# A change to a kernel

A Trainium2 kernel in Tile. Each change is traced through the code before it is run; then its result is given, and at the end why.

## The reference

~~~python
import numpy as np
import jax
import jax.numpy as jnp
def _softmax(x, axis=-1):
    return jax.nn.softmax(x, axis=axis)
def _gelu(x):
    return jax.nn.gelu(x, approximate=True)
def _silu(x):
    return jax.nn.silu(x)
def _sigmoid(x):
    return jax.nn.sigmoid(x)
def _layernorm(x, axis=-1, eps=1e-05):
    m = jnp.mean(x, axis=axis, keepdims=True)
    v = jnp.var(x, axis=axis, keepdims=True)
    return (x - m) / jnp.sqrt(v + eps)
def _scatter_add(tgt, idx, src, axis=0):
    return tgt.at[idx].add(src)
def _segment_sum(src, seg, n):
    return jax.ops.segment_sum(src, seg, n)
kernel_name = 'mk_gnn_preln_d1_gnn_r8_06bf6d'
def setup_inputs(seed: int=0):
    np.random.seed(seed)
    _w = jnp.asarray
    def _rec_inputs():
        import jax
        import jax.numpy as jnp
        _gk = jax.random.key(seed)
        x = -0.0003713 + 1 * jax.random.normal(jax.random.fold_in(_gk, 1), (12500, 256), jnp.float32)
        _s = jax.random.randint(jax.random.fold_in(_gk, 2), (100000,), 0, 12500, jnp.int32)
        _d = jax.random.randint(jax.random.fold_in(_gk, 3), (100000,), 0, 12500, jnp.int32)
        _loop = jnp.arange(12500, dtype=jnp.int32)
        src = jnp.concatenate([_s, _d, _loop])
        dst = jnp.concatenate([_d, _s, _loop])
        _o = jnp.argsort(dst, stable=True)
        src = src[_o]
        dst = dst[_o]
        edge_type_8 = jax.random.randint(jax.random.fold_in(_gk, 12), (212500,), 0, 8, jnp.int32)
        return (x, src, dst, edge_type_8)
    x, src, dst, edge_type_8 = _rec_inputs()
    def _L0_gnn_setup():
        import jax, jax.numpy as jnp
        import numpy as np
        N_NODES = 6250
        N_EDGES = 100000
        IN_FEAT = 256
        OUT_FEAT = 256
        NUM_RELS = 8
        ALPHA = 0.5
        key = jax.random.key(seed)
        k1, k2, k3, k4, k5, k6 = jax.random.split(key, 6)
        x = jax.random.normal(k1, (N_NODES, IN_FEAT), dtype=jnp.float32)
        edge_index = jax.random.randint(k2, (2, N_EDGES), 0, N_NODES, dtype=jnp.int64)
        edge_type = jax.random.randint(k3, (N_EDGES,), 0, NUM_RELS, dtype=jnp.int64)
        gain = float(np.sqrt(2.0))
        lim_w = gain * float(np.sqrt(6.0 / (IN_FEAT + OUT_FEAT)))
        weight = jax.random.uniform(k4, (NUM_RELS, IN_FEAT, OUT_FEAT), dtype=jnp.float32, minval=-lim_w, maxval=lim_w)
        loop_weight = jax.random.uniform(k5, (IN_FEAT, OUT_FEAT), dtype=jnp.float32, minval=-lim_w, maxval=lim_w)
        h_bias = jnp.zeros((OUT_FEAT,), dtype=jnp.float32)
        return {'edge_index': edge_index, 'x': x, 'edge_type': edge_type, 'weight': weight, 'h_bias': h_bias, 'loop_weight': loop_weight}
    _L0_gnn_all = _L0_gnn_setup()
    _L0_gnn_in = {k: v for k, v in _L0_gnn_all.items() if k in ('weight', 'h_bias', 'loop_weight')}
    del _L0_gnn_all
    return {'x': x, 'src': src, 'dst': dst, 'edge_type_8': edge_type_8, 'L0_gnn_weight': _L0_gnn_in['weight'], 'L0_gnn_h_bias': _L0_gnn_in['h_bias'], 'L0_gnn_loop_weight': _L0_gnn_in['loop_weight']}
def reference(x, src, dst, edge_type_8, L0_gnn_weight, L0_gnn_h_bias, L0_gnn_loop_weight):
    import jax
    import jax.numpy as jnp
    def _L0_gnn_ref(edge_index, x, edge_type, weight, h_bias, loop_weight):
        import jax, jax.numpy as jnp
        import numpy as np
        N_NODES = 6250
        N_EDGES = 100000
        IN_FEAT = 256
        OUT_FEAT = 256
        NUM_RELS = 8
        ALPHA = 0.5
        num_nodes = x.shape[0]
        src, dst = (edge_index[0], edge_index[1])
        hx = jnp.einsum('ni,rio->rno', x, weight)
        msg = hx[edge_type, src]
        agg = jax.ops.segment_sum(msg, dst, num_segments=num_nodes)
        node_repr = agg * jnp.asarray(ALPHA, x.dtype) ** 0.5
        node_repr = node_repr + h_bias
        loop_message = x @ loop_weight
        node_repr = node_repr + loop_message * jnp.asarray(1.0 - ALPHA, x.dtype) ** 0.5
        return node_repr
    edge_index = jnp.stack([src, dst])
    h = jnp.maximum(_layernorm(x, axis=-1), 0.0)
    x = x + _L0_gnn_ref(edge_index, h, edge_type_8, L0_gnn_weight, L0_gnn_h_bias, L0_gnn_loop_weight)
    return x
_drawn_inputs = setup_inputs
def setup_inputs(seed=0):
    import zlib
    import numpy as np
    out = dict(_drawn_inputs(seed))
    spreads = {'L0_gnn_h_bias': (0.0, 0.31)}
    factors = {}
    for name, (base, spread) in spreads.items():
        noise = np.random.default_rng([zlib.crc32(name.encode()), seed]).standard_normal(out[name].shape)
        drawn = base * np.exp(spread * noise) if base else spread * noise
        out[name] = jnp.asarray(drawn.astype(out[name].dtype))
    for name, factor in factors.items():
        out[name] = (out[name] * factor).astype(out[name].dtype)
    return out
~~~

## The kernel

This version passes the check below. Parts that the changes do not touch are left out, as marked.

~~~python
import dataclasses
from contextlib import ExitStack
import concourse.bass as bass
import concourse.tile as tile
from concourse import mybir
from concourse.masks import make_identity, make_lower_triangular
from concourse._compat import with_exitstack
F32 = mybir.dt.float32
BF16 = mybir.dt.bfloat16
I32 = mybir.dt.int32
AF = mybir.ActivationFunctionType
ALU = mybir.AluOpType
AX = mybir.AxisListType
PSUM = bass.MemoryType.PSUM
DRAM = bass.MemoryType.DRAM
SYNC_DEP = mybir.DependencyInfo(mybir.DependencyClass.Sync, mybir.DependencyReason.DATA)
DVE = mybir.EngineType.DVE
P = 128
SP = mybir.EngineType.SP
EPS = 1e-5
ALPHA = 0.5
XG = 4
EDGES = 267
LASTS = 22
WIN = 22
REACH = ((0, 22), (4, 18))
GROUP = 128
SLOTS = 6
CLEARED = 3
RING = GROUP * SLOTS
MSGS = 60
AHEAD = 58
QUAD = 4
LEAD = 8
PAIR = 2
LAG = 1
DELAY = 6
REST = 3
BATCH = 4
ROWS = 6
FIRST = 4
SINGLE = 64
FETCH = 3
SOURCES = 16
LATE = 8
PREP = 184
STEP = 2
OPS = 3
REGS = 16
class Plan:
    def __init__(self, N, E):
        U = PAIR * P
        first = P * U
        self.NU = NU = -(-E // U) if E <= first else P + -(-(E - first) // EDGES)
        self.EU = E - (NU - 1) * U if E <= first else E - first - (NU - P - 1) * EDGES
        self.NT = NU * PAIR - (1 if self.EU <= P else 0)
        self.rate = N / E * EDGES
        s = 6.5 * (E / 4) ** 0.5 + EDGES
        lines = [(U, 0), (EDGES, first - P * EDGES)]
        last = (1.1 * EDGES, 1.1 * (first - P * EDGES) - 0.1 * E - 1.5 * EDGES + s)
        self.low = [(a * N / E, (b - s) * N / E) for a, b in [*lines, last]]
        self.high = [(a * N / E, (b + s) * N / E) for a, b in lines]
        self.starts = list(range(0, N, GROUP))
        self.ends = self.starts[1:] + [N]
        self.NG = len(self.starts)
        self.last = [
            min([NU - 1, *(int((e + 2 - b) / a) + 1 for a, b in self.low)]) for e in self.ends]
        self.last[-1] = NU - 1
        self.first = [
            max(0, min(int((s - WIN - 2 - b) / a) for a, b in self.high) - 1) if s else 0
            for s in self.starts]
        self.blocks = [
            [k for k in range(1, -(-NU // P))
             if max(a * P * k + b for a, b in self.low) <= e + 2
             and max(a * min(NU - 1, P * k + P - 1) + b for a, b in self.high) + WIN + LASTS + 2 >= s]
            for s, e in zip(self.starts[::XG], self.starts[XG::XG] + [N])]
        self.typed = min([q for q, b in enumerate(self.blocks) if b], default=len(self.blocks))
        assert XG * self.typed >= SLOTS
def general_path(tc, x, src, dst, etype, bias, out, h32, w, wl, ident):
    nc = tc.nc
    N, D = x.shape
    E = src.shape[0]
    KC = D // P
    R = w.shape[2] // D
    with tc.tile_pool(name="gd", bufs=1, space=DRAM) as gd, \
            tc.tile_pool(name="gc", bufs=1) as gc, \
            tc.tile_pool(name="gs", bufs=1) as gs, \
            tc.tile_pool(name="gp", bufs=1, space=PSUM) as gp:
        hx = gd.tile([N * R, D], F32, name="hx")
        acc = gd.tile([N + P, D], F32, name="gacc")
        before = gc.tile([P, P], F32, name="before")
        make_lower_triangular(nc, before, val=1.0, diag=False)
        spare = gc.tile([P, 1], F32, name="spare")
        nc.gpsimd.iota(spare, pattern=[[0, 1]], base=N, channel_multiplier=1,
                       allow_small_or_imprecise_dtypes=True)
        bias_bc = gc.tile([P, D], F32, name="bias_bc")
        nc.sync.dma_start(
            bias_bc, bass.AP(tensor=bias.tensor, offset=bias.offset, ap=[[0, P], [1, D]]))
        def at(a, start, n):
            return a[start : start + n] if isinstance(start, int) else a[bass.ds(start, n)]
        def nodes(d0, n):
            hr = gs.tile([P, D], F32, name="g_hr")
            nc.sync.dma_start(hr[:n], at(h32, d0, n))
            xr = gs.tile([P, D], F32, name="g_xr")
            nc.sync.dma_start(xr[:n], at(x, d0, n))
            pt = gp.tile([P, KC, P], F32, name="g_pt")
            for c in range(KC):
                nc.tensor.transpose(pt[:, c, :n], hr[:n, c * P : (c + 1) * P], ident[:n, :n])
            ht = gs.tile([P, KC, P], F32, name="g_ht")
            nc.vector.tensor_copy(ht[:, :, :n], pt[:, :, :n])
            ph = gp.tile([P, D], F32, name="g_ph")
# ... lines 112 to 116 left out
            hs = gs.tile([P, R, D], F32, name="g_hs")
            for r in range(R):
                pr = gp.tile([P, D], F32, name="g_pr")
# ... lines 120 to 126 left out
        def edges(e0, n):
            column = [[1, n], [1, 1]]
            c = {}
            for name, a in (("s", src), ("d", dst), ("t", etype)):
                i = gs.tile([P, 1], I32, name=f"g_{name}")
                nc.sync.dma_start(i[:n], at(a, e0, n).rearrange("(p q) -> p q", q=1))
                c[name] = gs.tile([P, 1], F32, name=f"g_{name}f")
                nc.vector.tensor_copy(c[name][:n], i[:n])
            row = gs.tile([P, P], I32, name="g_row")
            nc.sync.dma_start(row[:n, :n], at(dst, e0, n).unsqueeze(0).to_broadcast([n, n]))
            same = gs.tile([P, P], F32, name="g_same")
            nc.vector.tensor_copy(same[:n, :n], row[:n, :n])
            nc.vector.tensor_scalar(same[:n, :n], same[:n, :n], c["d"][:n], None, op0=ALU.is_equal)
            earlier = gs.tile([P, P], F32, name="g_earlier")
            nc.vector.tensor_mul(earlier[:n, :n], same[:n, :n], before[:n, :n])
            moved = gs.tile([P, 1], F32, name="g_moved")
            nc.vector.tensor_reduce(moved[:n], earlier[:n, :n], AX.X, ALU.max)
            away = gs.tile([P, 1], F32, name="g_away")
            nc.vector.tensor_sub(away[:n], spare[:n], c["d"][:n])
            nc.vector.tensor_mul(away[:n], away[:n], moved[:n])
            to = gs.tile([P, 1], I32, name="g_to")
            nc.vector.tensor_add(to[:n], away[:n], c["d"][:n])
            of = gs.tile([P, 1], I32, name="g_of")
            nc.vector.scalar_tensor_tensor(
                of[:n], c["s"][:n], float(R), c["t"][:n], op0=ALU.mult, op1=ALU.add)
            m = gs.tile([P, D], F32, name="g_m")
# ... lines 153 to 155 left out
            ps = gp.tile([P, D], F32, name="g_ps")
            nc.tensor.matmul(ps[:n], same[:n, :n], m[:n], start=True, stop=True)
            ss = gs.tile([P, D], F32, name="g_ss")
# ... lines 159 to 181 left out
):
    nc = tc.nc
    N, D = x.shape
    E = src.shape[0]
    R = weight.shape[0]
    KC = D // P
    C = R * max(n for _, n in REACH)
    assert KC * R * WIN <= 512
    plan = Plan(N, E)
    NT = plan.NT
    U = PAIR * P
    NU = plan.NU
    EU = plan.EU
    NB = -(-NU // P)
    TB, SB = (R - 1).bit_length(), (LASTS - 1).bit_length()
# ... lines 197 to 199 left out
    dram = ctx.enter_context(tc.tile_pool(name="dram", bufs=1, space=DRAM))
    h32 = dram.tile([N, D], F32, name="h32")
    const = ctx.enter_context(tc.tile_pool(name="const", bufs=1))
    ident = const.tile([P, P], F32, name="ident")
    eps = const.tile([P, 1], F32, name="eps")
    ones = const.tile([P, 1], F32, name="ones")
    bias_in = const.tile([P, D], F32, name="bias_in")
    w = const.tile([P, KC, R * D], F32, name="w")
    wl = const.tile([P, KC, D], F32, name="wl")
    low = const.tile([P, NB], F32, name="low")
    high = const.tile([P, NB], F32, name="high")
    counts = const.tile([P, NB], F32, name="counts")
    line = const.tile([P, XG * GROUP], F32, name="line")
    node = const.tile([P, XG], F32, name="node")
    ones_b = const.tile([P, P], BF16, name="ones_b")
    zero = const.tile([P, 1], F32, name="zero")
    flag = const.tile([1, 1], I32, name="flag")
    NK = -(-N // RING)
    wraps = const.tile([P, NK], F32, name="wraps")
    def place_of(t):
        u, i = divmod(t, PAIR)
        return u // P, i, u % P
    with ExitStack() as main:
        ring = main.enter_context(tc.tile_pool(name="ringp", bufs=1))
        acc = ring.tile([P, KC, R, RING + 2 * WIN], F32, name="acc")
        ep = main.enter_context(tc.tile_pool(name="ep", bufs=1))
        rowp = main.enter_context(tc.tile_pool(name="rowp", bufs=ROWS))
        idx = main.enter_context(tc.tile_pool(name="idx", bufs=2))
        cols = main.enter_context(tc.tile_pool(name="cols", bufs=3))
        small = main.enter_context(tc.tile_pool(name="small", bufs=4))
        msgs = main.enter_context(tc.tile_pool(name="msgs", bufs=MSGS // PAIR))
        ohs = main.enter_context(tc.tile_pool(name="ohs", bufs=2 + LEAD // QUAD))
        early = main.enter_context(tc.tile_pool(name="early", bufs=1))
        marks = main.enter_context(tc.tile_pool(name="marks", bufs=1))
        selves = main.enter_context(tc.tile_pool(name="selves", bufs=SLOTS + 1))
        types = main.enter_context(tc.tile_pool(name="types", bufs=2))
        ps_e = main.enter_context(tc.tile_pool(name="ps_e", bufs=4, space=PSUM))
        ps_c = main.enter_context(tc.tile_pool(name="ps_c", bufs=1, space=PSUM))
        fixed = ps_c.tile([P, 512], F32, name="fixed")
# ... lines 239 to 241 left out
        ps_d = main.enter_context(tc.tile_pool(name="ps_d", bufs=1, space=PSUM))
        ps_o = main.enter_context(tc.tile_pool(name="ps_o", bufs=1, space=PSUM))
        outs = [ps_o.tile([P, 2, D], F32, name=f"po{i}") for i in range(2)]
# ... lines 245 to 249 left out
        def load_indices(b):
# ... lines 251 to 256 left out
            for name, a, more in (("s", src, 0), ("d", dst, 1 if b else 0), ("t", etype, 0)):
                n = ep.tile([P, EDGES + 1], I32, name=f"nat_{name}")
# ... lines 259 to 272 left out
        def turned(got, cols, to):
            def turn():
                pt = ps_d.tile([P, 512], F32, tag="pt", name="ptr")
                for i in range(PAIR):
                    half = slice(i * P, (i + 1) * P)
                    nc.tensor.transpose(pt[:, half], got[cols][:, half], ident)
                nc.vector.tensor_copy(to(), pt[:, :U])
            return [turn]
        def work_tile(got, name, tag, dtype=F32, n=EDGES):
            got[name] = ep.tile([P, n], dtype, tag=f"work{tag}", name=name)
            return got[name]
        def compacted(got, bit, bits):
            def step(k):
                m = work_tile(got, "moves", 5, I32)
                nc.vector.tensor_single_scalar(m, packed, 1 << (bit + k), op=ALU.bitwise_and)
                nc.vector.copy_predicated(
                    packed[:, : EDGES - (1 << k)], m[:, 1 << k :], packed[:, 1 << k :])
            return [lambda k=k: step(k) for k in range(bits)]
        def kept_sources(b, got):
            def keep():
                single[b] = idx.tile([P, P], I32, name="single")
                nc.vector.tensor_copy(single[b], got["sf"][:, P:U])
            return [] if b == 0 else [keep]
        def sources(b, got):
            if b == 0:
                def copy():
                    nc.vector.tensor_copy(work_tile(got, "sf", 2)[:, :U], got["s"][:, :U])
                return [copy, *turned(
                    got, "sf", lambda: gidx.setdefault(b, idx.tile([P, U], I32, name="gidx")))]
            def rises():
                nc.vector.tensor_tensor(
                    work_tile(got, "rise", 0), got["d"][:, 1:], got["d"][:, :EDGES], op=ALU.subtract)
            def stays():
                nc.vector.tensor_scalar(
                    work_tile(got, "stay", 1), got["rise"], 0.0, None, op0=ALU.is_equal)
                firsts[b] = small.tile([P, 1], F32, name="firsts")
                nc.vector.tensor_copy(firsts[b], got["d"][:, 0:1])
            def shifts():
                nc.vector.scalar_tensor_tensor(
                    work_tile(got, "code", 2), got["d"][:, :EDGES], firsts[b], got["stay"],
                    op0=ALU.subtract, op1=ALU.mult)
            def codes():
                nc.vector.scalar_tensor_tensor(
                    got["code"], got["code"], float(R), got["t"][:, :EDGES], op0=ALU.mult, op1=ALU.add)
            def packs():
                nc.vector.scalar_tensor_tensor(
                    packed, got["s"][:, :EDGES], float(1 << (TB + SB)), got["code"],
                    op0=ALU.mult, op1=ALU.add)
            def unpacks():
                nc.vector.tensor_single_scalar(
                    work_tile(got, "from", 5, I32)[:, :U], packed[:, :U], TB + SB,
                    op=ALU.logical_shift_right)
                nc.vector.tensor_scalar(
                    work_tile(got, "sf", 2)[:, :U], got["from"][:, :U], 0.0, float(N - 1),
                    op0=ALU.max, op1=ALU.min)
                nc.vector.tensor_single_scalar(
                    work_tile(got, "rest", 3, I32)[:, :U], packed[:, :U], (1 << (TB + SB)) - 1,
                    op=ALU.bitwise_and)
            return [rises, stays, shifts, codes, packs, *compacted(got, TB, SB), unpacks,
                    *turned(got, "sf", lambda: gidx.setdefault(b, idx.tile([P, U], I32, name="gidx"))),
                    *kept_sources(b, got)]
        def last_edges(b, got):
            if b == 0:
                return []
            def selves_():
                nc.vector.tensor_tensor(
                    work_tile(got, "same", 5), got["s"][:, :EDGES], got["d"][:, :EDGES], op=ALU.is_equal)
            def ends():
                nc.vector.scalar_tensor_tensor(
                    work_tile(got, "end", 4), got["rise"], 1.0, got["same"],
                    op0=ALU.is_equal, op1=ALU.mult)
            def moves():
                nc.vector.scalar_tensor_tensor(
                    got["rise"], got["d"][:, :EDGES], firsts[b], line[:, :EDGES],
                    op0=ALU.subtract, op1=ALU.subtract)
            def codes():
                nc.vector.scalar_tensor_tensor(
                    got["rise"], got["rise"], -2.0 * R, got["t"][:, :EDGES], op0=ALU.mult, op1=ALU.add)
            def packs():
                nc.vector.scalar_tensor_tensor(
                    packed, got["rise"], 1.0, got["end"],
                    op0=ALU.add, op1=ALU.mult)
            def number():
                got["ends"] = small.tile([P, 1], F32, name="number")
                nc.vector.tensor_reduce(got["ends"], got["end"], AX.X, ALU.add)
                stops[b] = small.tile([P, 1], F32, name="ends")
                nc.vector.tensor_tensor(stops[b], firsts[b], got["ends"], op=ALU.add)
            def kept():
                nc.vector.tensor_single_scalar(
                    work_tile(got, "kinds", 5, I32)[:, :LASTS], packed[:, :LASTS], 2 * R - 1,
                    op=ALU.bitwise_and)
                loops[b] = small.tile([P, 2, LASTS + 2], BF16, name="loops")
                nc.vector.scalar_tensor_tensor(
                    loops[b][:, 0, :LASTS], line[:, :LASTS], got["ends"], got["kinds"][:, :LASTS],
                    op0=ALU.is_lt, op1=ALU.mult)
            def begins():
                first = small.tile([P, 2], I32, name="parts")
                for i, m in enumerate((~255 & (1 << 24) - 1, 255)):
                    nc.vector.tensor_single_scalar(
                        first[:, i : i + 1], got["d"][:, 0:1], m, op=ALU.bitwise_and)
                nc.vector.tensor_copy(loops[b][:, 0, LASTS:], first)
                nc.vector.tensor_scalar(
                    loops[b][:, 1, :], loops[b][:, 0, :], -1.0, None, op0=ALU.mult)
            return [selves_, ends, moves, codes, packs, number,
                    *compacted(got, TB + 1, (EDGES - 1).bit_length()), kept, begins]
        def columns(b, got):
            halves = [(slice(i * P, (i + 1) * P), o, n) for i, (o, n) in enumerate(REACH)]
            def bases():
                if b == 0:
                    firsts[b] = got["d"][:, 0:1]
                got["base"] = small.tile([P, 1], F32, name="base")
                nc.vector.tensor_scalar(
                    got["base"], firsts[b], low[:, b : b + 1], high[:, b : b + 1],
                    op0=ALU.max, op1=ALU.min)
            def plain():
                nc.vector.tensor_scalar(
                    work_tile(got, "col", 2)[:, :U], got["d"][:, :U], got["base"], None,
                    op0=ALU.subtract)
            def plain_from():
                work_tile(got, "there", 1)
                for h, o, _ in halves:
                    nc.vector.tensor_scalar(
                        got["there"][:, h], got["col"][:, h], float(o), None, op0=ALU.is_ge)
            def plain_to():
                nc.vector.scalar_tensor_tensor(
                    got["there"][:, :U], got["col"][:, :U], float(WIN), got["there"][:, :U],
                    op0=ALU.is_lt, op1=ALU.mult)
            def plain_typed():
                nc.vector.scalar_tensor_tensor(
                    got["col"][:, :U], got["col"][:, :U], float(R), got["t"][:, :U],
                    op0=ALU.mult, op1=ALU.add)
            def plain_final():
                for h, o, _ in halves:
                    nc.vector.scalar_tensor_tensor(
                        got["col"][:, h], got["col"][:, h], float(1 - R * o), got["there"][:, h],
                        op0=ALU.add, op1=ALU.mult)
            def plain_sum():
                nc.vector.tensor_reduce(
                    counts[:, b : b + 1], got["there"][:, :U], AX.X, ALU.add)
            def offs():
                got["off"] = small.tile([P, 1], F32, name="off")
                nc.vector.tensor_tensor(got["off"], firsts[b], got["base"], op=ALU.subtract)
                got["add"] = small.tile([P, PAIR], F32, name="add")
                for i, (_, o, _) in enumerate(halves):
                    nc.vector.tensor_scalar(
                        got["add"][:, i : i + 1], got["off"], float(R), float(1 - R * o),
                        op0=ALU.mult, op1=ALU.add)
            def fits():
                got["fit"] = small.tile([P, 1], F32, name="fit")
                nc.vector.tensor_scalar(got["fit"], got["off"], 0.0, None, op0=ALU.is_ge)
                nc.vector.scalar_tensor_tensor(
                    got["fit"], got["off"], float(WIN), got["fit"], op0=ALU.is_le, op1=ALU.mult)
            def number():
                got["stays"] = small.tile([P, 1], F32, name="stays")
                nc.vector.tensor_reduce(got["stays"], got["stay"], AX.X, ALU.add)
            def there():
                nc.vector.tensor_scalar(
                    work_tile(got, "there", 1)[:, :U], line[:, :U], got["stays"], None, op0=ALU.is_lt)
            def moved():
                work_tile(got, "col", 2)
                for i, (h, _, _) in enumerate(halves):
                    nc.vector.tensor_scalar(
                        got["col"][:, h], got["rest"][:, h], got["add"][:, i : i + 1], 0.0,
                        op0=ALU.add, op1=ALU.max)
            def to():
                for h, _, n in halves:
                    nc.vector.scalar_tensor_tensor(
                        got["there"][:, h], got["col"][:, h], float(n * R), got["there"][:, h],
                        op0=ALU.is_le, op1=ALU.mult)
            def final():
                nc.vector.tensor_tensor(
                    got["col"][:, :U], got["col"][:, :U], got["there"][:, :U], op=ALU.mult)
            def valid():
                nc.vector.tensor_scalar(
                    got["there"][:, :U], got["col"][:, :U], 0.0, None, op0=ALU.is_gt)
            def sum_():
                got["valid"] = small.tile([P, 1], F32, name="valid")
                nc.vector.tensor_reduce(got["valid"], got["there"][:, :U], AX.X, ALU.add)
            def all_():
                nc.vector.scalar_tensor_tensor(
                    got["valid"], got["ends"], float(LASTS), got["valid"], op0=ALU.min, op1=ALU.add)
                nc.vector.tensor_tensor(
                    counts[:, b : b + 1], got["valid"], got["fit"], op=ALU.mult)
            if b == 0:
                return [
                    bases, plain, plain_from, plain_to, plain_typed, plain_final, plain_sum, *turned(
                        got, "col", lambda: col.setdefault(b, cols.tile([P, U], F32, name="cols")))]
            return [bases, offs, fits, number, there, moved, to, final, valid, sum_, all_,
                    *turned(got, "col", lambda: col.setdefault(b, cols.tile([P, U], F32, name="cols")))]
        def places(b, got):
            def wraps_():
                got["wrapped"] = small.tile([P, NK], F32, name="wrapped")
                nc.vector.tensor_scalar(
                    got["wrapped"], wraps, got["base"][:, 0:1], None, op0=ALU.is_lt)
            def turns():
                got["turns"] = small.tile([P, 1], F32, name="turns")
                nc.vector.tensor_reduce(got["turns"], got["wrapped"], AX.X, ALU.add)
            def position():
                got["pos"] = small.tile([P, 1], F32, name="pos")
                nc.vector.scalar_tensor_tensor(
                    got["pos"], got["turns"], float(-RING), got["base"][:, 0:1],
                    op0=ALU.mult, op1=ALU.add)
            def turn():
                pt = ps_d.tile([P, 512], F32, tag="pt", name="ptr")
                nc.tensor.transpose(pt[0:1, :P], got["pos"], ident)
                place[b] = small.tile([1, P], I32, name="offs")
                nc.vector.tensor_copy(place[b], pt[0:1, :P])
            return [wraps_, turns, position, turn]
        def verdict(got):
            def count():
                got["count"] = small.tile([P, 1], F32, name="count")
                nc.vector.tensor_reduce(got["count"], counts, AX.X, ALU.add)
            def compare():
                pt = ps_d.tile([P, 512], F32, tag="pt", name="ptr")
                nc.tensor.matmul(pt[0:1, 0:1], got["count"], ones, start=True, stop=True)
                nc.vector.tensor_scalar(flag, pt[0:1, 0:1], float(E), None, op0=ALU.not_equal)
            def load():
                state["general"] = nc.values_load(flag[0:1, 0:1], min_val=0, max_val=1)
            return [count, compare, load]
        place = {}
        def prepare(b):
            got = {}
            return [
                lambda: got.update(load_indices(b)), *sources(b, got), *last_edges(b, got),
                *columns(b, got), *places(b, got), *(verdict(got) if b == NB - 1 else [])]
        pieces = []
        for d in range(0, N, XG * P):
# ... lines 500 to 503 left out
        def rows_of(a, i):
            d, k, n = pieces[i]
            return a[d : d + k * n].rearrange("(k p) d -> p k d", p=n)
        def moments(rows_, n, k, name):
            stats = small.tile([P, BATCH, 6], F32, name=f"{name}stats")
            mv = small.tile([P, BATCH, 2], F32, name=f"{name}mv")
# ... lines 510 to 513 left out
            rstd = small.tile([P, BATCH], F32, name=f"{name}rstd")
            nc.scalar.activation(rstd[:n, :k], mv[:n, :k, 1], AF.Sqrt, bias=eps[:n], scale=1.0)
            shift = small.tile([P, BATCH], F32, name=f"{name}shift")
            def after():
                nc.vector.reciprocal(rstd[:n, :k], rstd[:n, :k])
                nc.vector.scalar_tensor_tensor(
                    shift[:n, :k], mv[:n, :k, 0], -1.0, rstd[:n, :k], op0=ALU.mult, op1=ALU.mult)
                for j in range(k):
                    nc.scalar.activation(
                        rows_[j], rows_[j], AF.Relu, bias=shift[:n, j : j + 1], scale=rstd[:n, j : j + 1])
            return after
        xts = {}
        def load_rows(i):
            if i < len(pieces):
                _, k, n = pieces[i]
                xts[i] = rowp.tile([P, XG, D], F32, tag="rows", name="xt")
                nc.sync.dma_start(xts[i][:n, :k, :], rows_of(x, i))
        def norm_rows(i):
            d, k, n = pieces[i]
            xt = xts.pop(i)
            after = moments([xt[:n, j, :] for j in range(k)], n, k, "n_")
            def rest():
                after()
                nc.sync.dma_start(rows_of(h32, i), xt[:n, :k, :])
                load_rows(i + ROWS - 2)
            return rest
        def gather(t):
            if t % PAIR == 0:
                both = msgs.tile([P, PAIR, D], F32, name="msg")
# ... lines 543 to 558 left out
        def load_sources(t, r0):
            b, _, u = place_of(t)
            _, vals = nc.values_load_multi_w_load_instructions(
                single[b][u : u + 1, r0 : r0 + SOURCES], engines=[SP], min_val=0, max_val=N - 1,
                skip_runtime_bounds_check_because="clamped to the table where they are computed")
            for i, v in reversed(list(enumerate(vals))):
                fetches.insert(0, lambda i=i, v=v: nc.sync.dma_start(
                    msg[t][r0 + i : r0 + i + 1, :], h32[bass.ds(v, 1), :]))
        def fetch(n):
            for _ in range(min(n, len(fetches))):
                fetches.pop(0)()
        def onehots(t):
            n = min(QUAD, NT - t)
            o = ohs.tile([P, QUAD // PAIR, PAIR, C], F32, tag="oh", name="oh")
# ... lines 573 to 584 left out
        def load_offsets(u0):
            n = min(REGS, NU - u0)
            b, q = divmod(u0, P)
            _, vals = nc.values_load_multi_w_load_instructions(
                place[b][0:1, q : q + n], engines=[DVE], min_val=0, max_val=RING - 1,
                skip_runtime_bounds_check_because="clamped to the ring where it is computed")
            for i, v in enumerate(vals):
                offsets[u0 + i] = v
        def edge_sums(t):
            m, o = msg.pop(t), oh.pop(t)
            if t % PAIR == 0:
                bank = ps_e.tile([P, 512], F32, name="ps")
# ... lines 597 to 608 left out
        def add_sums(u, ps):
            a = acc[:, :, :, bass.ds(offsets.pop(u), WIN)]
            a = dataclasses.replace(a, dep_tracking_offset=order)
            ps = ps.rearrange("p c (d r) -> p c r d", r=R)
            i = nc.vector.tensor_tensor(a, a, ps, op=ALU.add)
            added[u] = i.ins
            for g in range(1, plan.NG):
                if plan.first[g] == u:
                    assert not plan.first[g] or (g, "slot") in zeroed
                    for k in [k for k in zeroed if k[0] == g or k[1] == "wrap"]:
                        tc.add_manual_dep(
                            i.ins, zeroed.pop(k).name, SYNC_DEP, reason="columns are empty")
        def clear(g):
            s0 = g % SLOTS * GROUP
            a = acc[:, :, :, s0 : s0 + GROUP].rearrange("p c r d -> p (c r) d")
            i = nc.scalar.activation(a, zero.unsqueeze(2).to_broadcast([P, KC * R, GROUP]), AF.Copy)
            zeroed[g, "slot"] = i.ins
        def turn_nodes(g, pool):
            n = plan.ends[g] - plan.starts[g]
            rows_ = got["h", g // XG][:, g % XG, :]
            pst = ps_d.tile([P, 512], F32, tag="pt", name="pst")
            pst = pst[:, : KC * P].rearrange("p (c d) -> p c d", c=KC)
            for c in range(KC):
                nc.tensor.transpose(
                    pst[:, c, :n], rows_[:n, c * P : (c + 1) * P], ident[:n, :n])
            got["self", g] = pool.tile([P, KC, GROUP], F32, name="self_t")
            copy = nc.scalar.activation(got["self", g][:, :, :n], pst[:, :, :n], AF.Copy)
            return pst, copy.ins
        def begin(g):
# ... lines 638 to 642 left out
            for r in range(R):
# ... lines 644 to 646 left out
                if r == 0:
                    tc.add_manual_dep(i.ins, copy.name, SYNC_DEP, reason="one reader at a time")
            zeroed[g, "slot"] = i.ins
        def mark(q):
            while any(b not in loops for b in plan.blocks[q]):
                background.pop(0)[1]()
            marked[q] = []
            for k, b in enumerate(plan.blocks[q]):
                m = marks.tile([P, 2, XG * GROUP], BF16, tag=f"mark{k}", name="mark")
                for i, edge in enumerate((firsts[b], stops[b])):
                    nc.vector.tensor_scalar(
                        m[:, i, :], line, edge, float(-plan.starts[XG * q]),
                        op0=ALU.subtract, op1=ALU.is_ge)
                marked[q].append((b, m))
        def find_types(q):
            pt = ps_d.tile([P, 512], F32, tag="pt", name="ptt")
# ... lines 663 to 669 left out
            place_ = small.tile([P, XG], F32, name="place_")
            nc.vector.tensor_scalar(
                place_, pt[:, :, LASTS], float(-plan.starts[XG * q]), None, op0=ALU.add)
            nc.vector.tensor_tensor(place_, place_, pt[:, :, LASTS + 1], op=ALU.add)
            nc.vector.tensor_tensor(place_, node, place_, op=ALU.subtract)
            one = small.tile([P, XG, LASTS], F32, name="one")
            nc.vector.tensor_tensor(
                one, line[:, :LASTS].unsqueeze(1).to_broadcast([P, XG, LASTS]),
                place_.unsqueeze(2).to_broadcast([P, XG, LASTS]), op=ALU.is_equal)
            nc.vector.tensor_tensor(one, one, pt[:, :, :LASTS], op=ALU.mult)
            kinds = small.tile([P, XG], F32, name="kinds")
            nc.vector.tensor_reduce(kinds, one, AX.X, ALU.add)
            marked[q] = marks.tile([P, XG * GROUP], BF16, name="diagonal")
            for g in range(XG):
                nc.scalar.activation(
                    marked[q][:, g * GROUP : (g + 1) * GROUP], ident, AF.Copy,
                    scale=kinds[:, g : g + 1])
        def spread_types(q):
            pt = ps_d.tile([P, 512], F32, tag="pt", name="ptt")
            nc.tensor.matmul(pt, ones_b, marked.pop(q), start=True, stop=True)
            typed[q] = types.tile([P, XG * GROUP], BF16, name="types")
            nc.scalar.activation(typed[q], pt, AF.Copy)
        got = {}
        def load_groups(name, table, q):
            if XG * q >= plan.NG:
                return
            d0, d1 = plan.starts[XG * q], plan.ends[min(plan.NG, XG * (q + 1)) - 1]
            full, rest = divmod(d1 - d0, P)
            rows_ = got[name, q] = rowp.tile([P, XG, D], F32, tag="rows", name=f"{name}r")
            if full:
                nc.sync.dma_start(
                    rows_[:, :full, :],
                    table[d0 : d0 + full * P].rearrange("(k p) d -> p k d", p=P))
            if rest:
                nc.sync.dma_start(rows_[:rest, full, :], table[d0 + full * P : d1])
        def group_ahead(g):
            q, k = divmod(g, XG)
            def load(q):
                load_groups("x", x, q)
                if q < plan.typed:
                    load_groups("h", h32, q)
            work = []
            if g == 0:
                work.append((0.0, lambda: load(0)))
            if q < plan.typed:
                work.append((0.4, lambda: turn_nodes(g, early)))
            if k == XG - 2:
                work.append((0.0, lambda: load(q + 1)))
            return work
        def wrap(g):
            i = nc.vector.tensor_add(
                acc[:, :, :, 0:WIN], acc[:, :, :, 0:WIN], acc[:, :, :, RING : RING + WIN])
            tc.add_manual_dep(i.ins, added[plan.last[g]].name, SYNC_DEP, reason="sums complete")
            nc.vector.memset(acc[:, :, :, RING : RING + WIN], 0.0)
        def group_work(g):
            d0, n = plan.starts[g], plan.ends[g] - plan.starts[g]
            s0 = g % SLOTS * GROUP
            first_dep = [True]
            def product(r, c):
                if (r, c) == (R, 0):
                    got["out", g] = outs[g % 2][:, 0, :]
                if r == R:
                    lhs, rhs = got["self", g][:, c, :n], wl[:, c, :]
                else:
                    lhs, rhs = acc[:, c, r, s0 : s0 + n], w[:, c, r * D : (r + 1) * D]
                i = nc.tensor.matmul(got["out", g][:n], lhs, rhs, start=(r == R and c == 0),
                                     stop=(r == R - 1 and c == KC - 1))
                if (r, c) == (R, 0) and g < 2:
                    tc.add_manual_dep(i.ins, done["bias"], SYNC_DEP, reason="one engine at a time")
                if r < R and first_dep[0]:
                    first_dep[0] = False
                    tc.add_manual_dep(i.ins, added[plan.last[g]].name, SYNC_DEP, reason="sums complete")
            def finish():
                q, k = divmod(g, XG)
                rows_ = got["x", q]
                nc.vector.tensor_add(rows_[:n, k, :], rows_[:n, k, :], outs[g % 2][:n, 1, :])
                nc.vector.tensor_add(rows_[:n, k, :], rows_[:n, k, :], got["out", g][:n])
                if XG * (q + 1) >= plan.NG:
                    nc.sync.dma_start(out[d0 : d0 + n], rows_[:n, k, :])
                elif k == XG - 1:
                    first = plan.starts[XG * q]
                    nc.sync.dma_start(
                        out[first : d0 + n].rearrange("(k p) d -> p k d", p=P), rows_)
                b = g + SLOTS
                q, k = divmod(b, XG)
                if b < plan.NG:
                    if q < plan.typed:
                        clear(b)
                    else:
                        begin(b)
                if q + 1 >= plan.typed and XG * (q + 1) < plan.NG:
                    if k == XG // 4:
                        load_groups("h", h32, q + 1)
                    if k == XG - 2:
                        mark(q + 1)
                    if k == XG - 1:
                        done["late"].append((done["tile"] + REST, lambda: find_types(q + 1)))
                        done["late"].append((done["tile"] + 2 * REST, lambda: spread_types(q + 1)))
            def last():
                done["late"].append((done["tile"] + REST, finish))
            work = []
            for r in [R, *range(R)]:
                for c in range(KC):
                    work.append((0.55, lambda r=r, c=c: product(r, c)))
            work.append((0.0, last))
            return work
        with tc.manual_schedule():
# ... lines 777 to 781 left out
            iota_i = marks.tile([P, XG * GROUP], I32, tag="mark0", name="iota_i")
            nc.gpsimd.iota(iota_i, pattern=[[1, XG * GROUP]], base=0, channel_multiplier=0)
            node_i = small.tile([P, XG], I32, name="node_i")
            nc.gpsimd.iota(node_i, pattern=[[GROUP, XG]], base=0, channel_multiplier=1)
            tid = small.tile([P, NB], I32, name="tid")
            nc.gpsimd.iota(tid, pattern=[[P, NB]], base=0, channel_multiplier=1)
            for k in range(NK):
                nc.gpsimd.memset(wraps[:, k : k + 1], (k + 1) * RING - 0.5)
# ... lines 790 to 792 left out
            nc.vector.memset(zero, 0.0)
            head = len(sources(0, {}))
            for f in load[1 : 1 + head]:
                f()
            for t in range(min(AHEAD, NT)):
                gather(t)
            for bound, lines in ((low, plan.low), (high, plan.high)):
                whole = small.tile([P, NB], I32, name="whole")
                f = small.tile([P, NB], F32, name="bound_f")
                nc.vector.tensor_scalar(f, tid, *lines[0], op0=ALU.mult, op1=ALU.add)
                for a, b in lines[1:]:
                    other = small.tile([P, NB], F32, name="bound_o")
                    nc.vector.tensor_scalar(other, tid, a, b, op0=ALU.mult, op1=ALU.add)
                    nc.vector.tensor_max(f, f, other)
                nc.vector.tensor_scalar(
                    whole, f, 0.0, float(max(0, N - WIN)), op0=ALU.max, op1=ALU.min)
                nc.vector.tensor_copy(bound, whole)
            nc.vector.tensor_copy(line, iota_i)
# ... lines 811 to 820 left out
            def load_weights():
                nc.sync.dma_start(
                    bias_in, bass.AP(tensor=bias.tensor, offset=bias.offset, ap=[[0, P], [1, D]]))
                for c in range(KC):
                    nc.sync.dma_start(
                        w[:, c, :].rearrange("p (r o) -> p r o", r=R),
                        weight[:, c * P : (c + 1) * P, :].rearrange("r p o -> p r o"))
                    nc.sync.dma_start(wl[:, c, :], loop_weight[c * P : (c + 1) * P, :])
            def scale_weights():
                for o in outs:
                    i = nc.vector.tensor_copy(o[:, 1, :], bias_in)
                done["bias"] = i.ins.name
                for c in range(KC):
                    nc.scalar.mul(w[:, c, :], w[:, c, :], scale)
                    nc.scalar.mul(wl[:, c, :], wl[:, c, :], loop_scale)
                done["weights"] = True
            def norms_end(t):
                state["h32"] = t + AHEAD
                load_weights()
                background.append((t + 6, scale_weights))
                background.sort(key=lambda a: a[0])
            def blocks_ahead(t):
                for b in range(1, NB):
                    if t == max(0, U * b - PREP):
                        for k, f in enumerate(prepare(b)):
                            background.append((t + STEP * (k // OPS), f))
                        background.sort(key=lambda a: a[0])
            def batch(t):
                ts = [t + i for i in range(BATCH) if kind.get(t + i) == "x"]
                return [moments([msg[i] for i in ts], P, len(ts), "e_")] if ts else []
# ... lines 851 to 867 left out
            for t in range(NT):
# ... lines 869 to 894 left out
                if t % (PAIR * REGS) == 0 and t // PAIR + REGS < NU:
                    load_offsets(t // PAIR + REGS)
                ps = edge_sums(t)
                while background and background[0][0] <= t:
# ... lines 899 to 901 left out
                budget = total = 0.0
                for _, until, c, _ in queue:
                    total += c
                    budget = max(budget, total / max(1, until - t) + 1e-9)
                while queue and (budget > 0 and t >= queue[0][0] or t >= queue[0][1]):
                    _, _, c, f = queue.pop(0)
                    budget -= c
                    f()
                if t % PAIR == PAIR - 1 or t == NT - 1:
                    waiting.append((t // PAIR, ps))
                while waiting and (len(waiting) > LAG or t == NT - 1):
                    u, ps = waiting.pop(0)
                    add_sums(u, ps)
                    while (next_group < plan.NG and plan.last[next_group] <= u
                           and (done["weights"] or (NT <= 400 and done["norm"] == len(pieces)))):
                        g = next_group
                        while background and NT <= 400:
                            background.pop(0)[1]()
                        until = PAIR * (plan.first[g + SLOTS] - 3) - REST if g + SLOTS < plan.NG else NT - 1
                        ready = t + max(0, min(DELAY, NT - 1 - t - 2 * DELAY))
                        until = max(ready, min(until, ready + int(GROUP / plan.rate * PAIR)))
                        if g and g % SLOTS == 0:
                            wrap(g)
                        work = [] if g else group_ahead(0)
                        work += group_work(g)
                        if g + 1 < plan.NG:
                            work[-8:-8] = group_ahead(g + 1)
                        for c, f in work:
                            queue.append((ready, until, c, f))
                        next_group += 1
            while background:
                background.pop(0)[1]()
            while queue or late:
                if late:
                    late.pop(0)[1]()
                else:
                    queue.pop(0)[3]()
    with tc.If(state["general"]):
        general_path(tc, x, src, dst, etype, bias, out, h32, w, wl, ident)
_INS = ['x', 'src', 'dst', 'edge_type_8', 'L0_gnn_weight', 'L0_gnn_h_bias', 'L0_gnn_loop_weight']
def kernel(**inputs):
# ... lines 943 to 949 left out
    for name in _INS:
        a = _np.ascontiguousarray(inputs[name])
        arrays[f"in_{name}_dram"] = a
        args.append(nc.dram_tensor(f"in_{name}_dram", a.shape, _mybir.dt.from_np(a.dtype), kind="ExternalInput").ap())
    shape = tuple(inputs["x"].shape)
    args.append(nc.dram_tensor("out_0_dram", shape, _mybir.dt.float32, kind="ExternalOutput").ap())
# ... lines 956 to 960 left out
~~~

## The check

Each version is built for the chip and then run in the instruction-level simulator with its race detector on. The run must end, and the outputs must be finite and agree with the reference within bounds. A version can fail by a data race, a semaphore race, a deadlock, NaN or inf, wrong values, a read of memory that it has not written, or a refusal by the build. The simulator fills memory that was never written with NaN and refuses most reads of bytes that still belong to an earlier tile. Tile gives a tile its slot at its first write; tiles of one tag take their slots in the order in which the code first writes them, while other ready work may be reordered; a deadlock over slots is found when the kernel is built. The race detector takes semaphore waits and drains, with what follows from them, as order. Queue order serves between TensorE's matmuls and transposes, except in the row-tile case below; on another engine it does not order a compute instruction's write after an earlier compute instruction's read, whatever the distance. It also counts as data races, when nothing orders them, two engines on one PSUM bank and 32-partition quadrant, reads included; two matmuls from different row tiles of one tiling mode into one bank and quadrant; and two Pool instructions in which different Q7 cores both read or both write the same 16 partitions, the cores being counted from each operand's start partition. A wait on an engine's compute instruction covers its earlier compute instructions. Most reads of SBUF or PSUM bytes last written under another tensor's name are refused, padding included.

## Change 1, to the kernel above

~~~diff
--- before.py
+++ after.py
@@ -60,7 +60,8 @@
         last = (1.1 * EDGES, 1.1 * (first - P * EDGES) - 0.1 * E - 1.5 * EDGES + s)
         self.low = [(a * N / E, (b - s) * N / E) for a, b in [*lines, last]]
         self.high = [(a * N / E, (b + s) * N / E) for a, b in lines]
-        self.starts = list(range(0, N, GROUP))
+        self.pad = -N % GROUP
+        self.starts = [0, *range(GROUP - self.pad, N, GROUP)]
         self.ends = self.starts[1:] + [N]
         self.NG = len(self.starts)
         self.last = [
@@ -214,7 +215,7 @@
     ones_b = const.tile([P, P], BF16, name="ones_b")
     zero = const.tile([P, 1], F32, name="zero")
     flag = const.tile([1, 1], I32, name="flag")
-    NK = -(-N // RING)
+    NK = -(-(N + plan.pad) // RING)
     wraps = const.tile([P, NK], F32, name="wraps")
     def place_of(t):
         u, i = divmod(t, PAIR)
@@ -463,15 +464,16 @@
             def wraps_():
                 got["wrapped"] = small.tile([P, NK], F32, name="wrapped")
                 nc.vector.tensor_scalar(
-                    got["wrapped"], wraps, got["base"][:, 0:1], None, op0=ALU.is_lt)
+                    got["wrapped"], wraps, got["base"][:, 0:1], float(-RING),
+                    op0=ALU.is_lt, op1=ALU.mult)
             def turns():
                 got["turns"] = small.tile([P, 1], F32, name="turns")
                 nc.vector.tensor_reduce(got["turns"], got["wrapped"], AX.X, ALU.add)
             def position():
                 got["pos"] = small.tile([P, 1], F32, name="pos")
                 nc.vector.scalar_tensor_tensor(
-                    got["pos"], got["turns"], float(-RING), got["base"][:, 0:1],
-                    op0=ALU.mult, op1=ALU.add)
+                    got["pos"], got["turns"], float(plan.pad), got["base"][:, 0:1],
+                    op0=ALU.add, op1=ALU.add)
             def turn():
                 pt = ps_d.tile([P, 512], F32, tag="pt", name="ptr")
                 nc.tensor.transpose(pt[0:1, :P], got["pos"], ident)
@@ -693,15 +695,18 @@
         def load_groups(name, table, q):
             if XG * q >= plan.NG:
                 return
-            d0, d1 = plan.starts[XG * q], plan.ends[min(plan.NG, XG * (q + 1)) - 1]
-            full, rest = divmod(d1 - d0, P)
+            gs = range(XG * q, min(plan.NG, XG * (q + 1)))
             rows_ = got[name, q] = rowp.tile([P, XG, D], F32, tag="rows", name=f"{name}r")
-            if full:
+            first = gs[0]
+            if plan.ends[first] - plan.starts[first] < P:
                 nc.sync.dma_start(
-                    rows_[:, :full, :],
-                    table[d0 : d0 + full * P].rearrange("(k p) d -> p k d", p=P))
-            if rest:
-                nc.sync.dma_start(rows_[:rest, full, :], table[d0 + full * P : d1])
+                    rows_[: plan.ends[first], 0, :], table[: plan.ends[first]])
+                first += 1
+            k = first - gs[0]
+            if k < len(gs):
+                nc.sync.dma_start(
+                    rows_[:, k : len(gs), :],
+                    table[plan.starts[first] : plan.ends[gs[-1]]].rearrange("(k p) d -> p k d", p=P))
         def group_ahead(g):
             q, k = divmod(g, XG)
             def load(q):
@@ -744,7 +749,7 @@
                 rows_ = got["x", q]
                 nc.vector.tensor_add(rows_[:n, k, :], rows_[:n, k, :], outs[g % 2][:n, 1, :])
                 nc.vector.tensor_add(rows_[:n, k, :], rows_[:n, k, :], got["out", g][:n])
-                if XG * (q + 1) >= plan.NG:
+                if q == 0 or XG * (q + 1) >= plan.NG:
                     nc.sync.dma_start(out[d0 : d0 + n], rows_[:n, k, :])
                 elif k == XG - 1:
                     first = plan.starts[XG * q]
@@ -786,7 +791,7 @@
             tid = small.tile([P, NB], I32, name="tid")
             nc.gpsimd.iota(tid, pattern=[[P, NB]], base=0, channel_multiplier=1)
             for k in range(NK):
-                nc.gpsimd.memset(wraps[:, k : k + 1], (k + 1) * RING - 0.5)
+                nc.gpsimd.memset(wraps[:, k : k + 1], (k + 1) * RING - plan.pad - 0.5)
             nc.vector.memset(eps, EPS)
             nc.vector.memset(ones, 1.0)
             nc.vector.memset(ones_b, 1.0)
@@ -917,7 +922,7 @@
                         g = next_group
                         while background and NT <= 400:
                             background.pop(0)[1]()
-                        until = PAIR * (plan.first[g + SLOTS] - 3) - REST if g + SLOTS < plan.NG else NT - 1
+                        until = PAIR * (plan.first[g + SLOTS] - 3) - REST if g + SLOTS < plan.NG else NT + 2
                         ready = t + max(0, min(DELAY, NT - 1 - t - 2 * DELAY))
                         until = max(ready, min(until, ready + int(GROUP / plan.rate * PAIR)))
                         if g and g % SLOTS == 0:
~~~

### Trace

1. The hunks in order.
- Plan: `self.pad = -N % GROUP`, and `starts` becomes 0 followed by a range from `GROUP - pad`. This moves `ends`, `first`, `last` and `blocks`.
- `NK` counts `N + pad`. It sizes `wraps` and `wrapped`.
- `places`: `wraps_` now multiplies by -RING, and `position` adds `plan.pad`. Both feed `place` and the DVE offset registers into `acc`.
- `load_groups`: the short piece is now the first, not the last. It touches the "rows" tag tiles.
- `finish`: quad 0 stores each group by itself.
- The `wraps` memset subtracts the pad.
- `until` becomes NT + 2 where no group follows.

2. Numbers for the plan. N = 12500 = 97 * 128 + 84, so pad = 44. `range(84, 12500, 128)` gives 97 starts, with 12372 the last, and with the 0 in front NG = 98 as before. Group 0 is nodes 0..83, group 1 is 84..211, group 97 is 12372..12499. All but group 0 have 128 nodes. NK = ceil(12544/768) = 17, the same as ceil(12500/768), so `wraps` does not grow.

3. Do the wraps agree with the shifted ring? `wraps[k] = (k+1)*768 - 44 - 0.5`. The compare counts k where base + 44 >= 768(k+1). `tensor_scalar` takes the `[P,1]` base and then an immediate -768, giving -768 or 0. The reduce gives -768 * turns, and `position` gives base + 44 - 768 * turns. At base 0 this is 44. At base 723 it is 767, at 724 it is 0. At the highest base, 12478, it is 12522 - 16*768 = 234. All lie in 0..RING-1, exact in fp32. A window of 22 reaches column 788 at most, inside RING + 44. This arithmetic closes.

4. Which column holds node d? `add_sums` writes `acc[:, :, :, bass.ds(offsets.pop(u), WIN)]`, so window element j, which is node base + j, goes to column (d + 44) modulo 768, apart from the overhang that `wrap` folds. Node 84 goes to column 128, which is slot 1. Node 212 goes to 256, slot 2. Node 724 goes to virtual 768, slot 0 again for group 6. Groups 1 and up start exactly at `g % SLOTS * GROUP`. Node 0 goes to column 44, and group 0 therefore occupies columns 44..127.

5. Which columns does group 0 read? `group_work` has `s0 = g % SLOTS * GROUP` and `lhs, rhs = acc[:, c, r, s0 : s0 + n], w[...]`. Neither line is in the diff. For g = 0, s0 = 0 and n = 84 - 0 = 84, so the stationary operand is columns 0..83. Matmul output row i is then column i, which holds the sums of node i - 44. Rows 0..43 take columns with no node, and rows 44..83 take the sums of nodes 0..39. Sums of nodes 40..83, at columns 84..127, are never multiplied by any group.

6. Does another line shift group 0 back? `turn_nodes` puts the self rows at `[:, :, :n]` from column 0, so `got["self", 0]` has node i at column i. `finish` adds `got["out", g][:n]` to `rows_[:n, 0, :]`, and `load_groups` puts x row i at partition i. The output goes to `out[0:84]`. All three align row i with node i; only the ring reading is 44 columns off. `edge_sums` and `onehots` are partly left out, but neither is altered, and the base used for `col` is the unshifted `got["base"]`. Nothing printed compensates.

7. Are columns 0..43 unwritten, so that NaN comes first? The opening clearing is among lines left out and unchanged. The former group 0 read columns 0..127 and every window is accumulated by `tensor_tensor(a, a, ps)`, so columns 0..127 had to start at zero. The new read is a subset of that. Columns 0..43 hold zero until the first wrap, and the result stays finite.

8. Does the fallback hide it? `flag` compares the sum of `counts` with E. `counts` comes from validity of columns relative to base and from `fit`, not from `pos` or the group read. The diff leaves those terms alone, so the general path is not switched on by the misread and does not rewrite `out`.

9. Is the new `first` still after the clears? The slack s = 6.5*sqrt(53125) + 267, about 1765 edges. The first high line is 15.06u + 103.8. For g = 6, start 724, (724 - 24 - 103.8)/15.06 = 39.6, so first[6] = 38; it was 41. For group 0, (86 + 103.8)/15.06 = 12.6, so last[0] = 13; it was 16. `until` for group 0 is at most 2*(38-3) - 3 = 67, before t = 76. Both bounds moved earlier by about three units. Work also waits for `done["weights"]`, whose timing rests on `norms_end`, called in lines left out, so an assert over `zeroed` cannot be wholly excluded, nor is one shown.

10. Races around the slot. `first_dep` ties the first accumulator matmul to `added[13]`, which covers all of group 0's nodes and those up to 39. `clear(6)` writes columns 0..127 after `finish(0)` in code order, with the read of 0..83 tracked. The DVE adds to 84..127 are followed by that matmul chain. `wrap(6)` adds 768..789 to 0..21, matching node 724 onwards. No unordered pair appears.

11. Shapes in `load_groups`. q = 0: 84 rows into `rows_[:84, 0]`, then `table[84:468]`, 384 rows, into slots 1..3. q = 1: `table[468:980]` is 512 rows for four slots. q = 24: groups 96 and 97, `table[12244:12500]`, 256 rows into slots 0..1. The separate stores at q = 0 avoid a rearrange of 468 rows. These fit.

12. Types and marks. Block 1 begins near low 1823.7. Ends of quads are 468, 980, 1492, 2004, so typed = 3 and 12 >= SLOTS holds. `mark` and `find_types` use `starts[XG*q]` with uniform 128-node groups from there. `NT + 2` only spreads the closing queue, which the final loop drains.

13. Weighing. The misalignment of step 5 holds on every schedule. Eighty-four output rows get a missing or another node's aggregate, about 17 messages per node through all relation weights, large against x. The possible assert of step 9 is unsupported by printed lines. The forecast is finite but wrong output rows 0..83.

Verdict before the run: it gives wrong values (chance of passing: 4 in 100).

### Result

The version gave wrong values.

~~~text
output 0 (12500, 256): relative error 8.061e-02 (under 2e-2 is asked for); farthest at (39, 146): 1.4994018077850342 for -15.594051361083984
~~~

## Trying a fix

Step 5 found it: row 39 of the message lies in its rows 0..43, where `s0 = g % SLOTS * GROUP` reads empty column 39 although node 39 is summed at column 83. Group 0's read must start at `plan.pad`; the ring shift itself is intended.

~~~diff
--- before.py
+++ after.py
@@ -729,5 +729,5 @@
         def group_work(g):
             d0, n = plan.starts[g], plan.ends[g] - plan.starts[g]
-            s0 = g % SLOTS * GROUP
+            s0 = (plan.starts[g] + plan.pad) % RING
             first_dep = [True]
             def product(r, c):
~~~

For group 0 the start becomes 44, so the 84 rows read columns 44..127, nodes 0..83. Group 1 gives 84 + 44 = 128 and group 6 gives 768 % 768 = 0, so every later read is unchanged. The read stays inside slot 0, behind `added[13]` and before `clear(6)`. The build already passed its asserts, and no scheduling changes. A second fault hidden in left-out lines, or a race masked by the wrong values, is the small remaining risk. Chance of passing: 93 in 100.

The patched version passed the check.

The pass confirms that the ring read was the fault, and shows no race, deadlock or second wrong value behind it; the patched version was not run on a chip. The patch cures the fault. It adds no order and gives up no part of the change. `clear` keeps the unshifted start, which is right: it clears whole slots, and every group from 1 on starts at the first column of its slot. The start that `begin` uses is in left-out lines. The change's other hunks were tested only together.

## Why change 1 failed

Reader and writer have to map a node to one ring column. The rule comes from the code: `position` sets the writer's map, and `s0` in `group_work` is the reader's. Before the change every group started at a multiple of 128 and the position carried no pad, so `g % SLOTS * GROUP` agreed with it. A chip would compute the same wrong rows, because this is address arithmetic (not run).

The trace in hindsight. The forecast was right. Step 5 decided it, with step 4 for the writer's mapping and step 6 for the unshifted output rows.

Step 7 is false in "Columns 0..43 hold zero until the first wrap": a base of 724 or more gives a position from 0, so `add_sums` may write there from unit 42 at the earliest (the high bound is 721 at unit 41 and 736 at unit 42), while `wrap(6)` waits for `plan.last[6]` = 64.

Step 9 leaves out a term in "`until` for group 0 is at most 2*(38-3) - 3 = 67": the code takes `max(ready, min(67, ready + 16))`, so a `ready` later than 67 would exceed it.

The failing run settles that the build passed, that the `zeroed` assert did not fire, and that the fallback hid nothing. Step 7 leaned on the left-out clearing and step 9 on the left-out call of `norms_end`. The pass of the patched version shows that the shifted windows, `load_groups` and the stores of the first quad hold together once the reader follows.

To carry over. When a change shifts where data is written in a ring, recompute the start of every reader for the first, short group as well, since an index formula may stay right for all full groups and fail only there.
